# Per-bank release of the product PSUM banks between the tensor engine and its two readers in a Winograd-style group-norm and convolution kernel

A Trainium2 kernel in raw Bass, reviewed for correctness before it was run.

## The reference

~~~python
import numpy as np
import jax
import jax.numpy as jnp
def _softmax(x, axis=-1):
    return jax.nn.softmax(x, axis=axis)
def _gelu(x):
    return jax.nn.gelu(x, approximate=True)
def _silu(x):
    return jax.nn.silu(x)
def _sigmoid(x):
    return jax.nn.sigmoid(x)
def _layernorm(x, axis=-1, eps=1e-5):
    m = jnp.mean(x, axis=axis, keepdims=True)
    v = jnp.var(x, axis=axis, keepdims=True)
    return (x - m) / jnp.sqrt(v + eps)
def _scatter_add(tgt, idx, src, axis=0):
    return tgt.at[idx].add(src)
def _segment_sum(src, seg, n):
    return jax.ops.segment_sum(src, seg, n)
kernel_name = 'mk_conv_preact_d1_conv_nchw192_834165'
def setup_inputs(seed: int = 0):
    np.random.seed(seed)
    _w = jnp.asarray
    def _rec_inputs():
        import jax
        import jax.numpy as jnp
        _gk = jax.random.key(seed)
        x = -0.000357 + 1 * jax.random.normal(jax.random.fold_in(_gk, 1), (32, 192, 56, 56), jnp.float32)
        return x
    x = _rec_inputs()
    def _L0_conv_setup():
        import jax, jax.numpy as jnp
        import numpy as np
        B, CIN, H, W = (32, 192, 56, 56)
        COUT, K, PAD, STRIDE = (192, 3, 1, 1)
        key = jax.random.key(seed)
        k1, k2 = jax.random.split(key, 2)
        x = jax.random.normal(k1, (B, CIN, H, W), dtype=jnp.float32)
        weight = jax.random.normal(k2, (COUT, CIN * K * K), dtype=jnp.float32) * 0.02
        bias = jnp.zeros((COUT,), dtype=jnp.float32)
        return {'x': x, 'weight': weight, 'bias': bias}
    _L0_conv_all = _L0_conv_setup()
    _L0_conv_in = {k: v for k, v in _L0_conv_all.items() if k in ('weight', 'bias', )}
    del _L0_conv_all
    return {
        "x": x,
        "L0_conv_weight": _L0_conv_in["weight"],
        "L0_conv_bias": _L0_conv_in["bias"],
    }
def reference(x, L0_conv_weight, L0_conv_bias):
    import jax
    import jax.numpy as jnp
    def _L0_conv_ref(x, weight, bias):
        import jax, jax.numpy as jnp
        import numpy as np
        B, CIN, H, W = (32, 192, 56, 56)
        COUT, K, PAD, STRIDE = (192, 3, 1, 1)
        xp = jnp.pad(x, ((0, 0), (0, 0), (PAD, PAD), (PAD, PAD)))
        Bn, C, Hp, Wp = xp.shape
        Ho = (Hp - K) // STRIDE + 1
        Wo = (Wp - K) // STRIDE + 1
        patches = jnp.stack([xp[:, :, i:i + Ho * STRIDE:STRIDE, j:j + Wo * STRIDE:STRIDE] for i in range(K) for j in range(K)], axis=2)
        cols = patches.reshape(Bn, C * K * K, Ho * Wo)
        out = jnp.einsum('bkl,ok->bol', cols, weight) + bias[None, :, None]
        return out.reshape(Bn, COUT, Ho, Wo)
    def _gn(v, G=32, eps=1e-5):
        B_, C_, H_, W_ = v.shape
        g = v.reshape(B_, G, C_ // G, H_, W_)
        m = jnp.mean(g, axis=(2, 3, 4), keepdims=True)
        s = jnp.var(g, axis=(2, 3, 4), keepdims=True)
        return ((g - m) / jnp.sqrt(s + eps)).reshape(v.shape)
    def _ln_c(v, eps=1e-6):
        m = jnp.mean(v, axis=1, keepdims=True)
        s = jnp.var(v, axis=1, keepdims=True)
        return (v - m) / jnp.sqrt(s + eps)
    def _ln_t(v, eps=1e-5):
        m = jnp.mean(v, axis=-1, keepdims=True)
        s = jnp.var(v, axis=-1, keepdims=True)
        return (v - m) / jnp.sqrt(s + eps)
    def _to_tokens(v):
        B_, C_, H_, W_ = v.shape
        return v.reshape(B_, C_, H_ * W_).transpose(0, 2, 1)
    def _from_tokens(t, like):
        B_, C_, H_, W_ = like.shape
        return t.transpose(0, 2, 1).reshape(B_, C_, H_, W_)
    x = x + _L0_conv_ref(_gn(x), L0_conv_weight, L0_conv_bias)
    return x
_drawn_inputs = setup_inputs
def setup_inputs(seed=0):
    import zlib
    import numpy as np
    out = dict(_drawn_inputs(seed))
    spreads = {'L0_conv_bias': (0.0, 0.1)}
    factors = {}
    for name, (base, spread) in spreads.items():
        noise = np.random.default_rng([zlib.crc32(name.encode()), seed]).standard_normal(out[name].shape)
        drawn = base * np.exp(spread * noise) if base else spread * noise
        out[name] = jnp.asarray(drawn.astype(out[name].dtype))
    for name, factor in factors.items():
        out[name] = (out[name] * factor).astype(out[name].dtype)
    return out
~~~

## The kernel before

This version passed the check below.

~~~python
from contextlib import ExitStack
import numpy as np
import concourse.bass as bass
from concourse import mybir
F32 = mybir.dt.float32
F16 = mybir.dt.float16
BF16 = mybir.dt.bfloat16
I32 = mybir.dt.int32
ALU = mybir.AluOpType
ACT = mybir.ActivationFunctionType
AX = mybir.AxisListType
P = 128
IMAGES, CH, H, W = 32, 192, 56, 56
REST = CH - P
GROUPS, EPS = 32, 1e-5
PER_GROUP = CH // GROUPS
KX = 3
TAPS = 3 * KX
PAIRS = IMAGES // 2
OUT = 4
POINTS = OUT + 2
TILES = (4, 4, 3, 3)
STEPS = len(TILES)
FIRST_ROW = [OUT * sum(TILES[:j]) for j in range(STEPS)]
MAXT = max(TILES)
WP = W + 2
assert OUT * sum(TILES) == H
SLOT = {1: 0, 3: 1, 2: 2, 4: 3, 0: 4, 5: 5}
BANKS = POINTS // 2
A, B, R = 0, 1, 2
V_SCALE = 32.0
U_SCALE = 2.0 ** 14
LEAST = 2.0 ** -100
EXPONENT = 0x7F800000
PROLOGUE = [(R, 0), (A, 0), (B, 0), (R, 1)]
LEAD = len(PROLOGUE)
def group_matrices():
    a = np.arange(P) // PER_GROUP
    r = (P + np.arange(P) % REST) // PER_GROUP
    image = np.arange(P) // REST
    aa = a[:, None] == a[None]
    ra = r[:, None] == a[None]
    ar = a[:, None] == r[None]
    rr = (r[:, None] == r[None]) & (image[:, None] == image[None])
    mats = [aa, ra & (image[:, None] == 0), ra & (image[:, None] == 1),
            ar & (image[None] == 0), ar & (image[None] == 1), rr]
    return (np.stack(mats, axis=1) / PER_GROUP).astype(np.float32)
AA, RA0, RA1, AR0, AR1, RR = range(6)
def preact_conv(nc, x, w_rows, w_cols, bias, matrices, identity, out):
    with ExitStack() as ctx:
        def sb(name, shape, dt=F32):
            return ctx.enter_context(nc.sbuf_tensor(name, shape, dt))
        def sem(name):
            return ctx.enter_context(nc.semaphore(name))
        xt = sb("xt", [P, 2, 3, H, W])
        norm = sb("norm", [P, 2, OUT * MAXT + 2, W])
        diff = sb("diff", [P, MAXT, OUT, W])
        quad = sb("quad", [P, MAXT, 2, W])
        v = sb("v", [P, MAXT, POINTS, W])
        va = sb("va", [P, 2, 2, 2, MAXT, POINTS, WP], F16)
        vr = sb("vr", [P, 2, MAXT, POINTS, WP], F16)
        st = sb("st", [P, 2, 2, 2, MAXT, POINTS, WP], F16)
        m13 = sb("m13", [P, 2, 2 * MAXT * W])
        sums = sb("sums", [P, 2, 2 * MAXT * W])
        difs = sb("difs", [P, 2, 2 * MAXT * W])
        part = sb("part", [P, MAXT, OUT, W])
        ua = sb("ua", [P, 2, POINTS, KX, CH], F16)
        ur = sb("ur", [P, POINTS, KX, CH], F16)
        ul = sb("ul", [P, POINTS, CH], F16)
        us = sb("us", [P, POINTS, CH], F16)
        mats = sb("mats", [P, 6, P])
        ident = sb("ident", [P, P])
        ones = sb("ones", [P, P])
        biases = sb("biases", [P, 2])
        unscale = sb("unscale", [P, 2])
        minus = sb("minus", [P, 2])
        scales = sb("scales", [P, 6, 2])
        diag = sb("diag", [P, 2, P])
        row_scale = sb("row_scale", [P, CH])
        unread = sb("unread", [P, H * W], BF16)
        total = sb("total", [P, 3])
        neg_mean = sb("neg_mean", [P, 3])
        squares = sb("squares", [P, 3])
        ch_mean = sb("ch_mean", [P, 3])
        ch_var = sb("ch_var", [P, 3])
        mean = sb("mean", [P, 3])
        dev = sb("dev", [P, 3])
        spread = sb("spread", [P, 3])
        ve = sb("ve", [P, 3])
        sd = sb("sd", [P, 3])
        r0 = sb("r0", [P, 3])
        r1 = sb("r1", [P, 3])
        rstd = sb("rstd", [P, 2, 3])
        shift = sb("shift", [P, 2, 3])
        flat = xt[:, 1, :, :, :].rearrange("p u h w -> p (u h w)")
        WIDE = TAPS * CH
        wr = [flat[:, i * WIDE:(i + 1) * WIDE] for i in (0, 1)]
        wc = [flat[:, i * WIDE:(i + 1) * WIDE].rearrange("p (i k o) -> p i k o", i=3, k=KX)
              for i in (2, 3)]
        FU = POINTS * KX * CH
        assert FU == 2 * WIDE
        u = flat[:, 0:FU].rearrange("p (s k o) -> p s k o", s=POINTS, k=KX)
        low_rest = flat[:, 4 * WIDE:4 * WIDE + FU // 2].bitcast(F16)\
            .rearrange("p (s k o) -> p s k o", s=POINTS, k=KX)
        ps = ctx.enter_context(nc.psum_tensor("ps", [P, 8, 512], F32))
        STAT = 2 * BANKS
        x_loaded = [[sem(f"x_loaded{p}{t}") for t in range(3)] for p in range(2)]
        rows_loaded = sem("rows_loaded")
        cols_loaded = sem("cols_loaded")
        const_loaded = sem("const_loaded")
        cleared = sem("cleared")
        set_dve = sem("set_dve")
        diag_ready = sem("diag_ready")
        spread_out = sem("spread_out")
        weights_ready = sem("weights_ready")
        summed = sem("summed")
        moments_in = sem("moments_in")
        moments_out = sem("moments_out")
        var_ready = sem("var_ready")
        sd_ready = sem("sd_ready")
        stat_dve = sem("stat_dve")
        rstd_ready = sem("rstd_ready")
        sp_passed = sem("sp_passed")
        edged = sem("edged")
        normed = sem("normed")
        diffed = sem("diffed")
        v_ready = sem("v_ready")
        high_ready = sem("high_ready")
        low_ready = [sem(f"low_ready{t}") for t in range(3)]
        stacked = [sem("stacked0"), sem("stacked1")]
        products = sem("products")
        m13_ready = sem("m13_ready")
        halves = sem("halves")
        combined = sem("combined")
        residual = sem("residual")
        finished = sem("finished")
        y_stored = [sem("y_stored0"), sem("y_stored1")]
        STACK_INC = 8 * 16
        UNIT_INC = [16, 16, 32]
        PAIR_STORED = STEPS * sum(UNIT_INC)
        CREDIT = 16
        def outside(j):
            return (j == 0) + (j == STEPS - 1)
        def edges_before(j, t):
            order = [(R, 0), (A, 0), (B, 0), (R, 1), (A, 1), (B, 1), (R, 2), (A, 2), (B, 2), (R, 3), (A, 3), (B, 3)]
            return sum(outside(jj) for _, jj in order[:order.index((t, j)) + 1])
        block = ctx.enter_context(nc.Block())
        @block.sync
        def _(sp):
            def load(first, par):
                for t in (A, B):
                    sp.dma_start(xt[:, par, t], x[bass.ds(first + t, 1), 0:P].rearrange("n c h w -> (n c) h w"))\
                      .then_inc(x_loaded[par][t], 16)
                for i in (0, 1):
                    sp.dma_start(xt[i * REST:(i + 1) * REST, par, R],
                                 x[bass.ds(first + i, 1), P:CH].rearrange("n c h w -> (n c) h w"))\
                      .then_inc(x_loaded[par][R], 16)
            def store(first, par, t, j):
                rows = slice(FIRST_ROW[j], FIRST_ROW[j] + OUT * TILES[j])
                if t != R:
                    sp.dma_start(out[bass.ds(first + t, 1), 0:P, rows].rearrange("n c h w -> (n c) h w"),
                                 xt[:, par, t, rows]).then_inc(y_stored[par], 16)
                else:
                    for i in (0, 1):
                        sp.dma_start(out[bass.ds(first + i, 1), P:CH, rows].rearrange("n c h w -> (n c) h w"),
                                     xt[i * REST:(i + 1) * REST, par, t, rows]).then_inc(y_stored[par], 16)
            def stack(j, sp_):
                n = TILES[j] * POINTS * WP
                for i in (0, 1):
                    mine = slice(i * REST, (i + 1) * REST)
                    high = vr[mine, 0].rearrange("p t s c -> p (t s c)")
                    low = vr[mine, 1].rearrange("p t s c -> p (t s c)")
                    s1 = st[:, sp_, i, 0].rearrange("p t s c -> p (t s c)")
                    s2 = st[:, sp_, i, 1].rearrange("p t s c -> p (t s c)")
                    sp.dma_start(s1[0:REST, 0:n], high[:, 0:n]).then_inc(stacked[sp_], 16)
                    sp.dma_start(s1[REST:P, 0:n], low[:, 0:n]).then_inc(stacked[sp_], 16)
                    sp.dma_start(s2[0:REST, 0:n], high[:, 0:n]).then_inc(stacked[sp_], 16)
                    sp.dma_start(s2[REST:P, 0:n - 1], high[:, 1:n]).then_inc(stacked[sp_], 16)
            sp.dma_start(wr[0], w_rows[0:P]).then_inc(rows_loaded, 16)
            for i in (0, 1):
                sp.dma_start(wr[1][i * REST:(i + 1) * REST], w_rows[P:CH]).then_inc(rows_loaded, 16)
            sp.dma_start(mats[:], matrices).then_inc(const_loaded, 16)
            sp.dma_start(ident[:], identity).then_inc(const_loaded, 16)
            sp.dma_start(biases[:, 0:1], bias[0:P]).then_inc(const_loaded, 16)
            for i in (0, 1):
                sp.dma_start(biases[i * REST:(i + 1) * REST, 1:2], bias[P:CH]).then_inc(const_loaded, 16)
            load(0, 0)
            sp.dma_start(wc[0], w_cols[0:P]).then_inc(cols_loaded, 16)
            for i in (0, 1):
                sp.dma_start(wc[1][i * REST:(i + 1) * REST], w_cols[P:CH]).then_inc(cols_loaded, 16)
            for par in (0, 1):
                sp.sem_inc(y_stored[par], CREDIT)
            for k in (0, 1):
                sp.wait_ge(low_ready[R], k + 1)
                stack(k, k % 2)
            sp.wait_ge(weights_ready, 1)
            def body(m, last=False):
                for par in (0, 1):
                    final = last and par == 1
                    first = 4 * m + 2 * par
                    if not final:
                        sp.wait_ge(y_stored[1 - par], PAIR_STORED * (m + par) + CREDIT)
                        sp.sem_inc(sp_passed, 1)
                        load(first + 2, 1 - par)
                    for j in range(STEPS):
                        k = 8 * m + 4 * par + j
                        for t in (A, B, R):
                            sp.wait_ge(finished, 3 * k + t + 1 + 2)
                            sp.sem_inc(sp_passed, 1)
                            store(first, par, t, j)
                        if not (final and j >= 2):
                            sp.wait_ge(low_ready[R], k + 3)
                            sp.sem_inc(sp_passed, 1)
                            sp.wait_ge(products, 3 * BANKS * (k + 1))
                            stack((j + 2) % STEPS, j % 2)
            with sp.Fori(0, PAIRS // 2 - 1) as m:
                body(m)
            body(PAIRS // 2 - 1, last=True)
            for par in (0, 1):
                sp.wait_ge(y_stored[par], PAIR_STORED * PAIRS // 2 + CREDIT)
        @block.tensor
        def _(pe):
            def average(rnd):
                src = (ch_mean, spread)[rnd]
                terms = [(A, [(AA, A), (RA0, R)]), (B, [(AA, B), (RA1, R)]), (R, [(AR0, A), (AR1, B), (RR, R)])]
                for t, parts in terms:
                    for i, (mat, s) in enumerate(parts):
                        mm = nc.tensor.matmul(ps[:, STAT + rnd, t:t + 1], mats[:, mat], src[:, s:s + 1],
                                              start=(i == 0), stop=(i == len(parts) - 1))
                mm.then_inc(moments_out, 1)
            def bank_of_products(b, g_par, t, j):
                n, kp = TILES[j], j % 2
                images = (t,) if t != R else (0, 1)
                couts = slice(0, P) if t != R else slice(P, CH)
                for s in (2 * b, 2 * b + 1):
                    at_cols = slice((s % 2) * n * W, (s % 2 + 1) * n * W)
                    def parts(i, part, kx):
                        return va[:, kp, i, part, 0:n, s, kx:kx + W]
                    def stacks(i, which, kx):
                        return st[:, kp, i, which, 0:n, s, kx:kx + W]
                    terms = []
                    for kx in range(KX):
                        terms += [(ua[:, 0, s, kx, couts], parts, 0, kx),
                                  (ua[:, 1, s, kx, couts], parts, 0, kx),
                                  (ua[:, 0, s, kx, couts], parts, 1, kx)]
                    terms += [(ur[:, s, kx, couts], stacks, 0, kx) for kx in range(KX)]
                    terms += [(ul[:, s, couts], stacks, 0, KX - 1), (us[:, s, couts], stacks, 1, 0)]
                    for i_term, (lhs, tile_of, which, kx) in enumerate(terms):
                        for i in images:
                            at = slice(0, P) if t != R else slice(i * REST, (i + 1) * REST)
                            mm = nc.tensor.matmul(ps[at, BANKS * g_par + b, at_cols], lhs, tile_of(i, which, kx),
                                                  start=(i_term == 0), stop=(i_term == len(terms) - 1))
                mm.then_inc(products, 1)
            pe.wait_ge(const_loaded, 80)
            pe.wait_ge(cleared, 1)
            pe.wait_ge(diag_ready, 1)
            nc.tensor.matmul(ps[:, 0, 0:P], ones[:], diag[:, 0], start=True, stop=True)
            nc.tensor.matmul(ps[:, 1, 0:REST], ones[0:REST], diag[0:REST, 1, 0:REST], start=True, stop=True)\
              .then_inc(spread_out, 1)
            for rnd in (0, 1):
                pe.wait_ge(moments_in, rnd + 1)
                average(rnd)
            pe.wait_ge(weights_ready, 1)
            def body(n, last=False):
                for j in range(STEPS):
                    k = STEPS * n + j
                    for t in (A, B, R):
                        g_par = (j + t) % 2
                        pe.wait_ge(finished, 3 * k + t + 1)
                        if t != R:
                            pe.wait_ge(low_ready[t], k + 1)
                        if t == A:
                            pe.wait_ge(stacked[j % 2], STACK_INC * (2 * n + j // 2 + 1))
                        for b in range(BANKS):
                            rnd = {(2, A, 1): 0, (2, B, 0): 1}.get((j, t, b))
                            if rnd is not None and not last:
                                pe.wait_ge(moments_in, 2 * n + 3 + rnd)
                                average(rnd)
                            bank_of_products(b, g_par, t, j)
            with pe.Fori(0, PAIRS - 1) as n:
                body(n)
            body(PAIRS - 1, last=True)
        @block.scalar
        def _(act):
            SUM_STEPS = 7
            def x_flat(par, t):
                return xt[:, par, t].rearrange("p h w -> p (h w)")
            def sum_x(p, par, t, m):
                act.wait_ge(x_loaded[par][t], UNIT_INC[t] * (m + 1))
                if not (isinstance(p, int) and p == 0 and t == A):
                    act.wait_ge(summed, SUM_STEPS * p + t)
                nc.scalar.activation(unread[:], x_flat(par, t), ACT.Copy, accum_out=total[:, t:t + 1])\
                  .then_inc(summed, 1)
            def negate_means(p):
                act.wait_ge(summed, SUM_STEPS * p + 3)
                nc.scalar.mul(neg_mean[:], total[:], -1.0 / (H * W)).then_inc(summed, 1)
            def sum_squares(p, par, t):
                act.wait_ge(summed, SUM_STEPS * p + 4 + t)
                nc.scalar.activation(unread[:], x_flat(par, t), ACT.Square, bias=neg_mean[:, t:t + 1],
                                     accum_out=squares[:, t:t + 1]).then_inc(summed, 1)
            def deviation(p):
                act.wait_ge(var_ready, p + 1)
                nc.scalar.activation(sd[:], ve[:], ACT.Sqrt).then_inc(sd_ready, 1)
            def normalise(q_par, t, par, j):
                first, n = FIRST_ROW[j] - 1, OUT * TILES[j] + 2
                top, bottom = max(first, 0), min(first + n, H)
                nc.scalar.activation(norm[:, q_par, top - first:bottom - first], xt[:, par, t, top:bottom],
                                     ACT.Identity, bias=shift[:, par, t:t + 1], scale=rstd[:, par, t:t + 1])\
                  .then_inc(normed, 1)
            def high(q, t, j):
                n = TILES[j]
                act.wait_ge(v_ready, q + 1)
                to = va[:, j % 2, t, 0, 0:n] if t != R else vr[:, 0, 0:n]
                nc.scalar.copy(to[:, :, :, 1:1 + W].rearrange("p t s c -> p (t s) c"),
                               v[:, 0:n].rearrange("p t s c -> p (t s) c")).then_inc(high_ready, 1)
            for t in (A, B, R):
                sum_x(0, 0, t, 0)
            negate_means(0)
            for t in (A, B, R):
                sum_squares(0, 0, t)
            deviation(0)
            act.wait_ge(cleared, 3)
            act.wait_ge(const_loaded, 80)
            act.wait_ge(rstd_ready, 1)
            normalise(0, R, 0, 0)
            following = PROLOGUE[1:] + [(A, 1)]
            for q, (t, k) in enumerate(PROLOGUE):
                if q:
                    act.wait_ge(v_ready, q)
                nt, nk = following[q]
                normalise((q + 1) % 2, nt, 0, nk)
                if (t, k) == (R, 1):
                    act.wait_ge(stacked[0], STACK_INC)
                high(q, t, k)
            act.wait_ge(weights_ready, 1)
            def body(m, last=False):
                for par in (0, 1):
                    final = last and par == 1
                    p, p_par = 2 * m + par + 1, 1 - par
                    for j in range(STEPS):
                        k = 8 * m + 4 * par + j
                        n = TILES[j] * W
                        for t in (A, B, R):
                            g_par = (j + t) % 2
                            c = t // 2
                            act.wait_ge(products, 3 * BANKS * k + BANKS * t + 1)
                            bank = ps[:, BANKS * g_par]
                            nc.scalar.activation(m13[:, g_par, 0:n], bank[:, 0:n], ACT.Identity,
                                                 bias=biases[:, c:c + 1], scale=unscale[:, c:c + 1])
                            nc.scalar.mul(m13[:, g_par, n:2 * n], bank[:, n:2 * n], unscale[:, c:c + 1])\
                              .then_inc(m13_ready, 1)
                            ahead = {A: 1, B: 1, R: 2}[t]
                            if not (final and j + ahead >= STEPS):
                                if t == R:
                                    act.wait_ge(stacked[(j + 1) % 2],
                                                STACK_INC * (4 * m + 2 * par + (j + 1) // 2 + 1))
                                high(LEAD + 3 * k + t, t, (j + ahead) % STEPS)
                            nt, nj = (t + 1) % 3, j + {A: 1, B: 2, R: 2}[t]
                            if (j, t) == (2, B) and not final:
                                act.wait_ge(rstd_ready, p + 1)
                            if not (final and nj >= STEPS):
                                normalise((LEAD + j + t + 1) % 2, nt, (par + nj // STEPS) % 2, nj % STEPS)
                            if final:
                                continue
                            if (j, t) == (0, R):
                                sum_x(p, p_par, A, m + par)
                                sum_x(p, p_par, B, m + par)
                            if (j, t) == (1, A):
                                sum_x(p, p_par, R, m + par)
                                negate_means(p)
                                sum_squares(p, p_par, A)
                            if (j, t) == (1, B):
                                sum_squares(p, p_par, B)
                                sum_squares(p, p_par, R)
                            if (j, t) == (2, A):
                                deviation(p)
            with act.Fori(0, PAIRS // 2 - 1) as m:
                body(m)
            body(PAIRS // 2 - 1, last=True)
        @block.vector
        def _(dve):
            setup_steps = [0]
            def link(ins):
                setup_steps[0] += 1
                ins.then_inc(set_dve, 1)
                dve.wait_ge(set_dve, setup_steps[0])
            CHAIN = 13
            def link_stat(ins, p, i):
                ins.then_inc(stat_dve, 1)
                dve.wait_ge(stat_dve, CHAIN * p + i)
            def channel_moments(p):
                dve.wait_ge(summed, 7 * p + 7)
                link_stat(nc.vector.tensor_scalar(ch_mean[:], neg_mean[:], -1.0, None, ALU.mult), p, 1)
                link_stat(nc.vector.tensor_scalar(ch_var[:], squares[:], 1.0 / (H * W), None, ALU.mult), p, 2)
                dve.sem_inc(moments_in, 1)
            def group_mean(p):
                dve.wait_ge(moments_out, 2 * p + 1)
                link_stat(nc.vector.tensor_copy(mean[:], ps[:, STAT, 0:3]), p, 3)
                link_stat(nc.vector.tensor_tensor(dev[:], ch_mean[:], mean[:], ALU.subtract), p, 4)
                link_stat(nc.vector.tensor_tensor(dev[:], dev[:], dev[:], ALU.mult), p, 5)
                link_stat(nc.vector.tensor_tensor(spread[:], dev[:], ch_var[:], ALU.add), p, 6)
                dve.sem_inc(moments_in, 1)
            def group_var(p):
                dve.wait_ge(moments_out, 2 * p + 2)
                link_stat(nc.vector.tensor_scalar(ve[:], ps[:, STAT + 1, 0:3], EPS, None, ALU.add), p, 7)
                dve.sem_inc(var_ready, 1)
            def group_rstd(p, par):
                dve.wait_ge(sd_ready, p + 1)
                link_stat(nc.vector.reciprocal(r0[:], sd[:]), p, 8)
                link_stat(nc.vector.tensor_tensor(r1[:], ve[:], r0[:], ALU.mult), p, 9)
                link_stat(nc.vector.scalar_tensor_tensor(r1[:], r1[:], -0.5, r0[:], ALU.mult, ALU.mult), p, 10)
                link_stat(nc.vector.tensor_scalar(r1[:], r1[:], V_SCALE, 1.5 * V_SCALE, ALU.mult, ALU.add), p, 11)
                link_stat(nc.vector.tensor_tensor(rstd[:, par], r0[:], r1[:], ALU.mult), p, 12)
                link_stat(nc.vector.scalar_tensor_tensor(shift[:, par], mean[:], -1.0, rstd[:, par],
                                                         ALU.mult, ALU.mult), p, 13)
                dve.sem_inc(rstd_ready, 1)
            def set_edges(q_par, j):
                if j == 0:
                    nc.vector.memset(norm[:, q_par, 0], 0.0).then_inc(edged, 1)
                if j == STEPS - 1:
                    nc.vector.memset(norm[:, q_par, OUT * TILES[j] + 1], 0.0).then_inc(edged, 1)
            def differences(q, q_par, j, p, t):
                n = TILES[j]
                dve.wait_ge(normed, q + 1)
                if outside(j):
                    dve.wait_ge(edged, 6 * p + edges_before(j, t))
                g = norm[:, q_par]
                nc.vector.tensor_tensor(diff[:, 0:n].rearrange("p t i c -> p (t i c)"),
                                        g[:, 2:OUT * n + 2].rearrange("p h c -> p (h c)"),
                                        g[:, 0:OUT * n].rearrange("p h c -> p (h c)"), ALU.subtract)
                d12 = g[:, 1:1 + OUT * n].rearrange("p (t i) c -> p t (i c)", i=OUT)[:, :, 0:2 * W]
                d34 = g[:, 1:1 + OUT * n].rearrange("p (t i) c -> p t (i c)", i=OUT)[:, :, 2 * W:4 * W]
                nc.vector.scalar_tensor_tensor(quad[:, 0:n].rearrange("p t i c -> p t (i c)"), d12, -4.0, d34,
                                               ALU.mult, ALU.add).then_inc(diffed, 1)
            def transform(q, j):
                n = TILES[j]
                dve.wait_ge(diffed, q + 1)
                d01 = diff[:, 0:n, 0:2].rearrange("p t i c -> p t (i c)")
                d23 = diff[:, 0:n, 2:4].rearrange("p t i c -> p t (i c)")
                nc.vector.scalar_tensor_tensor(v[:, 0:n, 4:6].rearrange("p t i c -> p t (i c)"), d01, -4.0, d23,
                                               ALU.mult, ALU.add)
                for i, f in ((3, 2.0), (4, -2.0)):
                    nc.vector.scalar_tensor_tensor(v[:, 0:n, SLOT[i]], diff[:, 0:n, 1], f, diff[:, 0:n, 2],
                                                   ALU.mult, ALU.add)
                nc.vector.tensor_tensor(v[:, 0:n, SLOT[1]], quad[:, 0:n, 1], quad[:, 0:n, 0], ALU.add)
                nc.vector.tensor_tensor(v[:, 0:n, SLOT[2]], quad[:, 0:n, 1], quad[:, 0:n, 0], ALU.subtract)\
                  .then_inc(v_ready, 1)
            def low(q, t, j):
                n = TILES[j]
                dve.wait_ge(high_ready, q + 1)
                src = va[:, j % 2, t] if t != R else vr
                view = lambda part_: src[:, part_, 0:n, :, 1:1 + W].rearrange("p t s c -> p (t s) c")
                nc.vector.tensor_tensor(view(1), v[:, 0:n].rearrange("p t s c -> p (t s) c"), view(0),
                                        ALU.subtract).then_inc(low_ready[t], 1)
            def form_halves(k, t, g_par, j):
                n, c = 2 * TILES[j] * W, t // 2
                dve.wait_ge(m13_ready, 3 * k + t + 1)
                dve.wait_ge(products, 3 * BANKS * k + BANKS * t + 2)
                m24 = ps[:, BANKS * g_par + 1, 0:n]
                nc.vector.scalar_tensor_tensor(sums[:, g_par, 0:n], m24, unscale[:, c:c + 1], m13[:, g_par, 0:n],
                                               ALU.mult, ALU.add)
                nc.vector.scalar_tensor_tensor(difs[:, g_par, 0:n], m24, minus[:, c:c + 1], m13[:, g_par, 0:n],
                                               ALU.mult, ALU.add).then_inc(halves, 1)
            def combine(k, t, g_par, j):
                n = TILES[j]
                dve.wait_ge(halves, 3 * k + t + 1)
                for row, (src, f) in enumerate(((sums, 1.0), (difs, 2.0), (sums, 4.0), (difs, 8.0))):
                    one, two = (src[:, g_par, i * n * W:(i + 1) * n * W].rearrange("p (t c) -> p t c", c=W)
                                for i in (0, 1))
                    ins = nc.vector.scalar_tensor_tensor(part[:, 0:n, row], two, f, one, ALU.mult, ALU.add)
                ins.then_inc(combined, 1)
            def add_x(k, t, par, j):
                n = TILES[j]
                dve.wait_ge(combined, 3 * k + t + 1)
                y = xt[:, par, t, FIRST_ROW[j]:FIRST_ROW[j] + OUT * n].rearrange("p h c -> p (h c)")
                nc.vector.tensor_tensor(y, part[:, 0:n].rearrange("p t i c -> p (t i c)"), y, ALU.add)\
                  .then_inc(residual, 1)
            def finish(k, t, g_par, par, j):
                n, c = TILES[j], t // 2
                dve.wait_ge(residual, 3 * k + t + 1)
                dve.wait_ge(products, 3 * BANKS * k + BANKS * t + 3)
                y = xt[:, par, t, FIRST_ROW[j]:FIRST_ROW[j] + OUT * n].rearrange("p (t i) c -> p t i c", i=OUT)
                for i, row in ((0, 0), (1, 3)):
                    m = ps[:, BANKS * g_par + 2, i * n * W:(i + 1) * n * W].rearrange("p (t c) -> p t c", c=W)
                    ins = nc.vector.scalar_tensor_tensor(y[:, :, row], m, unscale[:, c:c + 1], y[:, :, row],
                                                         ALU.mult, ALU.add)
                ins.then_inc(finished, 1)
            nc.vector.memset(ones[:], 1.0).then_inc(cleared, 1)
            for tile_ in (va[:].rearrange("p a b c t s w -> p (a b c t s) w"),
                          vr[:].rearrange("p c t s w -> p (c t s) w")):
                nc.vector.memset(tile_[:, :, 0:WP:WP - 1], 0.0).then_inc(cleared, 1)
            dve.sem_inc(finished, 2)
            dve.wait_ge(rows_loaded, 48)
            for c in (0, 1):
                nc.vector.tensor_reduce(scales[:, 0, c:c + 1], wr[c], AX.X, ALU.max).then_inc(set_dve, 1)
                nc.vector.tensor_reduce(scales[:, 1, c:c + 1], wr[c], AX.X, ALU.min).then_inc(set_dve, 1)
            setup_steps[0] = 4
            dve.wait_ge(set_dve, 4)
            link(nc.vector.scalar_tensor_tensor(scales[:, 2], scales[:, 1], -1.0, scales[:, 0],
                                                ALU.mult, ALU.max))
            link(nc.vector.tensor_scalar(scales[:, 3], scales[:, 2], LEAST, None, ALU.max))
            link(nc.vector.tensor_scalar(scales[:, 4].bitcast(I32), scales[:, 3].bitcast(I32), EXPONENT, None,
                                         ALU.bitwise_and))
            link(nc.vector.tensor_scalar(unscale[:], scales[:, 4], 1.0 / (U_SCALE * V_SCALE), None, ALU.mult))
            link(nc.vector.tensor_scalar(minus[:], unscale[:], -1.0, None, ALU.mult))
            link(nc.vector.reciprocal(scales[:, 5], unscale[:]))
            dve.wait_ge(const_loaded, 80)
            for c in (0, 1):
                link(nc.vector.tensor_scalar(diag[:, c], ident[:], scales[:, 5, c:c + 1], 1.0 / V_SCALE,
                                             ALU.mult, ALU.mult))
            dve.sem_inc(diag_ready, 1)
            dve.wait_ge(spread_out, 1)
            link(nc.vector.tensor_copy(row_scale[:, 0:P], ps[:, 0, 0:P]))
            link(nc.vector.tensor_copy(row_scale[:, P:CH], ps[:, 1, 0:REST]))
            dve.wait_ge(cols_loaded, 48)
            def weights(c):
                g = wc[c]
                for i in range(3):
                    for kx in range(KX):
                        ins = nc.vector.tensor_tensor(g[:, i, kx], g[:, i, kx], row_scale[:], ALU.mult)
                link(ins)
                g0, g1, g2 = (g[:, i].rearrange("p k o -> p (k o)") for i in range(3))
                to = {i: u[:, SLOT[i]].rearrange("p k o -> p (k o)") for i in range(POINTS)}
                nc.vector.tensor_scalar(to[0], g0, 0.25, None, ALU.mult)
                nc.vector.tensor_copy(to[5], g2)
                nc.vector.tensor_tensor(to[1], g0, g2, ALU.add)
                link(nc.vector.scalar_tensor_tensor(to[3], g2, 4.0, g0, ALU.mult, ALU.add))
                nc.vector.tensor_tensor(to[2], to[1], g1, ALU.subtract)
                link(nc.vector.scalar_tensor_tensor(to[4], g1, -2.0, to[3], ALU.mult, ALU.add))
                nc.vector.tensor_tensor(to[1], to[1], g1, ALU.add)
                link(nc.vector.scalar_tensor_tensor(to[3], g1, 2.0, to[3], ALU.mult, ALU.add))
                for i, f in ((1, -1.0 / 6), (2, -1.0 / 6), (3, 1.0 / 24), (4, 1.0 / 24)):
                    ins = nc.vector.tensor_scalar(to[i], to[i], f, None, ALU.mult)
                link(ins)
                high_, low_ = (ua[:, 0], ua[:, 1]) if c == 0 else (ur[:], low_rest)
                link(nc.vector.tensor_copy(high_, u))
                link(nc.vector.tensor_tensor(low_, u, high_, ALU.subtract))
            weights(0)
            channel_moments(0)
            group_mean(0)
            group_var(0)
            group_rstd(0, 0)
            for q_, (_, k) in enumerate(PROLOGUE[:2]):
                set_edges(q_, k)
            for q, (t, k) in enumerate(PROLOGUE):
                differences(q, q % 2, k, 0, t)
                if q == 1:
                    set_edges(0, PROLOGUE[2][1])
                transform(q, k)
                low(q, t, k)
                if q == 0:
                    weights(1)
                    for i in (0, 1):
                        mine = slice(i * REST, (i + 1) * REST)
                        link(nc.vector.tensor_copy(us[mine], low_rest[mine, :, i]))
                    link(nc.vector.tensor_copy(ul[:], low_rest[:, :, KX - 1]))
                    dve.sem_inc(weights_ready, 1)
            def body(m, last=False):
                for par in (0, 1):
                    final = last and par == 1
                    p, p_par = 2 * m + par + 1, 1 - par
                    for j in range(STEPS):
                        k = 8 * m + 4 * par + j
                        for t in (A, B, R):
                            g_par = (j + t) % 2
                            q, q_par = LEAD + 3 * k + t, (LEAD + j + t) % 2
                            ahead = {A: 1, B: 1, R: 2}[t]
                            jj = (j + ahead) % STEPS
                            of = 2 * m + par + (j + ahead) // STEPS
                            prepares = not (final and j + ahead >= STEPS)
                            if prepares:
                                differences(q, q_par, jj, of, t)
                            nj = j + {A: 1, B: 2, R: 2}[t]
                            if not (final and nj >= STEPS):
                                set_edges(1 - q_par, nj % STEPS)
                            form_halves(k, t, g_par, j)
                            if prepares:
                                transform(q, jj)
                            combine(k, t, g_par, j)
                            if not final and (j, t) == (1, R):
                                channel_moments(p)
                            add_x(k, t, par, j)
                            if prepares:
                                low(q, t, jj)
                            finish(k, t, g_par, par, j)
                            if final:
                                continue
                            if (j, t) == (1, R):
                                group_mean(p)
                            if (j, t) == (2, A):
                                group_var(p)
                                group_rstd(p, p_par)
            with dve.Fori(0, PAIRS // 2 - 1) as m:
                body(m)
            body(PAIRS // 2 - 1, last=True)
def kernel(x, L0_conv_weight, L0_conv_bias):
    import concourse.bacc as bacc
    from concourse.bass_utils import run_bass_kernel_spmd
    weight = np.ascontiguousarray(L0_conv_weight)
    arrays = {
        "x": np.ascontiguousarray(x),
        "w_rows": weight,
        "w_cols": np.ascontiguousarray(weight.reshape(CH, CH, 3, KX).transpose(1, 2, 3, 0)),
        "bias": np.ascontiguousarray(L0_conv_bias).reshape(CH, 1),
        "matrices": group_matrices(),
        "identity": np.eye(P, dtype=np.float32),
    }
    nc = bacc.Bacc("TRN2", target_bir_lowering=False, num_devices=1)
    args = [nc.dram_tensor(name, a.shape, F32, kind="ExternalInput").ap() for name, a in arrays.items()]
    out = nc.dram_tensor("out", (IMAGES, CH, H, W), F32, kind="ExternalOutput").ap()
    preact_conv(nc, *args, out)
    r = run_bass_kernel_spmd(nc, [arrays], core_ids=[0])
    return r.results[0]["out"]
~~~

## The change

Each unit's products fill three PSUM banks, and two sets of banks alternate between units. Before, the tensor engine waited for the whole unit two back to be finished before writing any of the three. Now each bank is released by its own last reader: bank 0 by `m13_ready`, bank 1 by `halves`, bank 2 by `finished`. Each of these semaphores is primed with `FREE = 2` credits so that the first two units start at once, and the tensor engine can begin a unit earlier.

~~~diff
--- before.py
+++ after.py
@@ -137,8 +137,9 @@
         y_stored = [sem("y_stored0"), sem("y_stored1")]
         STACK_INC = 8 * 16
         UNIT_INC = [16, 16, 32]
         PAIR_STORED = STEPS * sum(UNIT_INC)
+        FREE = 2
         CREDIT = 16
         def outside(j):
             return (j == 0) + (j == STEPS - 1)
         def edges_before(j, t):
@@ -204,9 +205,9 @@
                         load(first + 2, 1 - par)
                     for j in range(STEPS):
                         k = 8 * m + 4 * par + j
                         for t in (A, B, R):
-                            sp.wait_ge(finished, 3 * k + t + 1 + 2)
+                            sp.wait_ge(finished, 3 * k + t + 1 + FREE)
                             sp.sem_inc(sp_passed, 1)
                             store(first, par, t, j)
                         if not (final and j >= 2):
                             sp.wait_ge(low_ready[R], k + 3)
@@ -265,9 +266,8 @@
                 for j in range(STEPS):
                     k = STEPS * n + j
                     for t in (A, B, R):
                         g_par = (j + t) % 2
-                        pe.wait_ge(finished, 3 * k + t + 1)
                         if t != R:
                             pe.wait_ge(low_ready[t], k + 1)
                         if t == A:
                             pe.wait_ge(stacked[j % 2], STACK_INC * (2 * n + j // 2 + 1))
@@ -275,8 +275,9 @@
                             rnd = {(2, A, 1): 0, (2, B, 0): 1}.get((j, t, b))
                             if rnd is not None and not last:
                                 pe.wait_ge(moments_in, 2 * n + 3 + rnd)
                                 average(rnd)
+                            pe.wait_ge((m13_ready, halves, finished)[b], 3 * k + t + 1)
                             bank_of_products(b, g_par, t, j)
             with pe.Fori(0, PAIRS - 1) as n:
                 body(n)
             body(PAIRS - 1, last=True)
@@ -453,18 +454,18 @@
                 nc.vector.tensor_tensor(view(1), v[:, 0:n].rearrange("p t s c -> p (t s) c"), view(0),
                                         ALU.subtract).then_inc(low_ready[t], 1)
             def form_halves(k, t, g_par, j):
                 n, c = 2 * TILES[j] * W, t // 2
-                dve.wait_ge(m13_ready, 3 * k + t + 1)
+                dve.wait_ge(m13_ready, 3 * k + t + 1 + FREE)
                 dve.wait_ge(products, 3 * BANKS * k + BANKS * t + 2)
                 m24 = ps[:, BANKS * g_par + 1, 0:n]
                 nc.vector.scalar_tensor_tensor(sums[:, g_par, 0:n], m24, unscale[:, c:c + 1], m13[:, g_par, 0:n],
                                                ALU.mult, ALU.add)
                 nc.vector.scalar_tensor_tensor(difs[:, g_par, 0:n], m24, minus[:, c:c + 1], m13[:, g_par, 0:n],
                                                ALU.mult, ALU.add).then_inc(halves, 1)
             def combine(k, t, g_par, j):
                 n = TILES[j]
-                dve.wait_ge(halves, 3 * k + t + 1)
+                dve.wait_ge(halves, 3 * k + t + 1 + FREE)
                 for row, (src, f) in enumerate(((sums, 1.0), (difs, 2.0), (sums, 4.0), (difs, 8.0))):
                     one, two = (src[:, g_par, i * n * W:(i + 1) * n * W].rearrange("p (t c) -> p t c", c=W)
                                 for i in (0, 1))
                     ins = nc.vector.scalar_tensor_tensor(part[:, 0:n, row], two, f, one, ALU.mult, ALU.add)
@@ -488,9 +489,10 @@
             nc.vector.memset(ones[:], 1.0).then_inc(cleared, 1)
             for tile_ in (va[:].rearrange("p a b c t s w -> p (a b c t s) w"),
                           vr[:].rearrange("p c t s w -> p (c t s) w")):
                 nc.vector.memset(tile_[:, :, 0:WP:WP - 1], 0.0).then_inc(cleared, 1)
-            dve.sem_inc(finished, 2)
+            for banks_free in (m13_ready, halves, finished):
+                dve.sem_inc(banks_free, FREE)
             dve.wait_ge(rows_loaded, 48)
             for c in (0, 1):
                 nc.vector.tensor_reduce(scales[:, 0, c:c + 1], wr[c], AX.X, ALU.max).then_inc(set_dve, 1)
                 nc.vector.tensor_reduce(scales[:, 1, c:c + 1], wr[c], AX.X, ALU.min).then_inc(set_dve, 1)
~~~

## The check

The check is the build for the chip, then a run in the instruction-level simulator with its race detector on. The run must end, and the outputs must be finite and agree with the reference within bounds. The ways it can end:

A. it passes
B. a data race: two accesses to the same memory (SBUF, PSUM or DRAM) that nothing orders, a PSUM bank conflict among them
C. a semaphore race: a wait that different increments can meet, or an increment or clear that is not ordered with a wait and can change what the wait sees
D. deadlock or hang: instructions wait on each other for ever, whether the build finds the cycle, the simulator stops, or the run times out
E. NaN or inf turns up in an output or on the way
F. wrong values: finite, but they differ from the reference by more than the check allows
G. a read of memory that was never written or still holds another tile's data, or an access out of bounds
H. the build refuses the kernel: no space, an operand or instruction that the hardware rules do not allow, or a check of the builder such as low-precision accumulation
I. the chip stops the program with an error

## The review, before the run

Number the units u = 3k + t. Since k = 4n + j, the bank set `(j + t) % 2` equals u % 2.

**PSUM banks: safe.**
- Bank 0 is read only by the two ScalarE instructions, and the second carries `m13_ready`.
- Bank 1 is read by `form_halves`, whose second instruction carries `halves`.
- Bank 2 is read by `finish`, whose last instruction carries `finished`.
- `pe.wait_ge((m13_ready, halves, finished)[b], 3 * k + t + 1)` with two credits means the reader in unit u-2 is done.
- Banks 6 and 7 (`STAT`) keep their `moments_in` / `moments_out` handshake.

**Credits: consistent.**
- The vector engine adds 2 to all three semaphores before `weights_ready`. PE and ScalarE pass `weights_ready` before they use them, so the mixed DVE and ScalarE increments on `m13_ready` are ordered.
- Every other wait on them gained `+ FREE`: `form_halves`, `combine` and the store. `finished` was already offset.

**Deadlock: none found.**
- `average(0)` at (2, A, bank 1) needs `channel_moments`, which DVE runs in (1, R).
- `average(1)` at (2, B, bank 0) needs `group_mean`, which DVE runs after `finish` of (1, R). Neither depends on a later PE bank.

**va, vr, st: safe.** `high` follows a `products` wait that covers all earlier units. `stack` still waits for `products` and `low_ready[R]`.

**norm and xt: safe.** `normed`, `v_ready`, `finished` and `y_stored` are unchanged in effect.

**m13: least trust.** This SBUF buffer also has two slots. ScalarE writes `m13[:, g_par, ...]`, and DVE reads it in `form_halves`. ScalarE's only direct wait before the write is `act.wait_ge(products, 3 * BANKS * k + BANKS * t + 1)`.
- Formerly bank 0 of unit u started after `finished` of u-2, so `products` also implied that `form_halves(u-2)` had read `m13`.
- Now bank 0 needs only `m13_ready` of u-2. That is ScalarE's own increment and says nothing about DVE's read.

In the steady state another edge saves it. In unit u ScalarE runs `high(LEAD + 3 * k + t, ...)`, which waits for `v_ready`. `transform` raises `v_ready` after `form_halves(u)` in DVE order, so ScalarE cannot reach unit u+2 too early.

In the last pair that edge disappears: `if not (final and j + ahead >= STEPS)` skips `high` for (2, R), (3, A), (3, B) and (3, R). `normalise` is skipped for those units too, and `continue` skips the statistics.

Take n = 15:
- (2, R) is u = 188, (3, A) is 189, (3, B) is 190 and (3, R) is 191.
- ScalarE's write in 190 waits for `products >= 571`, which is bank 0 of 190.
- PE gates that bank on `m13_ready >= 191`, which is 189 real increments, so unit 188's ScalarE copy is done.
- PE's strongest earlier DVE wait is bank 2 of 189: `finished >= 190`, so units up to 187 are done.
- The `low_ready[B]` wait is met by work in (2, B), u = 187. The `stacked` wait is older still.

No path runs from `form_halves(188)` to ScalarE's write of the same slot, columns 0 to 335, in unit 190. Units 189 and 191 form the same pair on the other slot. On PE, `halves(188)` gates only bank 1 of 190, which is after the bank that releases ScalarE.

Unit 189 against 187 is ordered, because (2, B) still runs `high`.

In time DVE would probably have read first, so the values may be right. A detector that follows semaphore order sees a write after an unordered read.

**Numerics, shapes, dtypes and initialisation:** unchanged.

Chances: A 7%, B 86%, C 3%, D 1%, E 0.5%, F 1.5%, G 0.5%, H 0.3%, I 0.2%.

Forecast: B

## The result

The version failed with a data race.

~~~text
RaceCondition: Single-core race (core 0)
WRITE(m13) without proper synchronization with prior op READ(m13) which is DVE instruction #3600, but this WRITE is only synchronized with DVE instructions through #3598.
Prior Instruction I-6052 : DVE TensorScalarPtr out=[dt.float32@difs_set:[[896, 128], [1, 336]]] in=[dt.float32@ps_set+512:[[4096, 128], [1, 336]], dt.float32@minus_set+1:[[2, 128], [1, 1]], dt.float32@m13_set:[[896, 128], [1, 336]]] op0=AluOpType.mult reverse0=False op1=AluOpType.add reverse1=False apply_transpose=False is_tensor_scalar_addr=False is_scalar_tensor_tensor=True is_tensor_tensor_scan=False negate_second_output=False  update:S[halves]++1
Current Instruction I-4190 : ACT Activation wait:S[products]>=571 out=[dt.float32@m13_set:[[896, 128], [1, 168]]] in=[dt.float32@ps_set:[[4096, 128], [1, 168]], dt.float32@biases_set:[[2, 128], [1, 1]], dt.float32@unscale_set:[[2, 128], [1, 1]], 0] func=ActivationFunctionType.Identity 
~~~

## The repair

A later version passed the same check. Against the failing version:

~~~diff
--- before.py
+++ after.py
@@ -345,6 +345,7 @@
                             g_par = (j + t) % 2
                             c = t // 2
                             act.wait_ge(products, 3 * BANKS * k + BANKS * t + 1)
+                            act.wait_ge(halves, 3 * k + t + 1)
                             bank = ps[:, BANKS * g_par]
                             nc.scalar.activation(m13[:, g_par, 0:n], bank[:, 0:n], ACT.Identity,
                                                  bias=biases[:, c:c + 1], scale=unscale[:, c:c + 1])
~~~

## Why

**What the change removed.** `m13` has two slots, chosen by `g_par`. ScalarE writes `m13[:, g_par, ...]` and the vector engine reads it in `form_halves`. Before the change, `pe.wait_ge(finished, 3 * k + t + 1)` stood in front of all three banks of a unit. ScalarE's `act.wait_ge(products, 3 * BANKS * k + BANKS * t + 1)` therefore also implied that the vector engine had finished the unit two back, including its read of `m13`.

The new line `pe.wait_ge((m13_ready, halves, finished)[b], 3 * k + t + 1)` guards bank 0 with `m13_ready`. ScalarE raises that semaphore itself. It proves that PSUM bank 0 has been read, but says nothing about who has read the SBUF copy in `m13`. The PSUM release is correct. The SBUF buffer behind it lost the reuse guard that had covered every unit.

**Why it appears in the last pair.** Elsewhere another edge covers the gap. In unit u = 3k + t, ScalarE calls `high`, which waits for `v_ready`. `transform` raises `v_ready` after `form_halves(u)` in vector-engine order. The condition `if not (final and j + ahead >= STEPS)` drops that call in the last pair from (2, R) on.

**Matching the message.**
- The wait `products>=571` means 9k + 3t + 1 = 571, so k = 63 and t = B: unit 190, (3, B), slot 0. Its width is 3 × 56 = 168.
- The prior read has `minus_set+1`, so c = 1 and t = R. It reads `ps_set+512`, bank 1, so `g_par` is 0. Its width is 336 = 2 × 3 × 56, so the step has three tiles. That is (2, R). In the last pair this is k = 62, unit 188.
- The PE wait that reaches furthest into the vector engine's work before bank 0 of unit 190 is `finished >= 190`, for bank 2 of unit 189. Less the two credits, that is 188 units, 0 to 187.
- Between `finish(187)` and the reported read, the vector engine issues only the `sums` instruction, because `differences` and `set_edges` are skipped there. This fits "only synchronized with DVE instructions through #3598" against #3600, if waits are not numbered.

By the same count units 189 and 191 form an unordered pair on slot 1. The tool's message names one pair only.

**The repair.** The added line is `act.wait_ge(halves, 3 * k + t + 1)`, placed before both ScalarE writes of `m13`. The instruction that raises `halves` is the last reader of `m13` in a unit. With two credits the wait at unit u needs u − 1 real increments, so units 0 to u − 2 have been read. At unit 190 it asks for 191, which is 189 real increments, through unit 188. The line orders the reported pair, and the 189/191 pair likewise. It cures the fault and does not merely silence the check.

PE may still fill bank 0 early, since the repair adds a wait to ScalarE and changes none of PE's waits. The `+ FREE` offsets, the priming loop and the PE waits for banks 1 and 2 have nothing to do with the fault, and the repair leaves them alone.

The evidence does not settle whether any value came out wrong in the failing run, or what the extra wait costs.

## On a chip

It could do harm: the Trainium skill, in "Trainium Architecture — The Big Picture", states that the engines run independently and that unsynchronised access to the same memory is a real hazard. If ScalarE reached unit 190 first, unit 188's `sums` and `difs` would take unit 190's bank 0 values. In code order PE must still multiply bank 2 of unit 189 and bank 0 of unit 190 after `finish(187)`, while the vector engine has only `sums` and `difs` of unit 188 to run before those reads are done, so it would probably read first; nothing shown times this.

## The review in hindsight

The review was right, in the letter, the buffer, the slot and the unit pair. The deciding step was to ask what the new bank 0 release proves: "That is ScalarE's own increment and says nothing about DVE's read."

The second step was to keep going after the steady state turned out to be covered by `high` and `v_ready`, and to look for the trips where that edge is skipped. Its numbers, `products >= 571`, units 188 and 190 and "units up to 187 are done", agree with the tool's message. The guess that the vector engine would have read first in time remains untested.

## What to carry to other kernels

When a wait on a late event is replaced by a wait on an earlier one, list every buffer the old wait protected, not only the one the change is about. Here the PSUM banks were released correctly, while the two-slot SBUF copy behind them lost its guard. An edge that covers the steady state may be missing in a peeled last trip, so trace those units separately with the guard conditions applied. In each unit, check that a buffer's writer is ordered, directly or through a chain of waits, after every read of the contents it overwrites.
